# A change to a kernel

A Trainium2 kernel in Tile for eight cores. Each change is traced through the code before it is run; then its result is given, and at the end why.

## The inputs

From the reference program:

~~~python
kernel_name = 'mk_prb_d1_jaxref_r4_fc8c6e'
_drawn_inputs = setup_float32
def setup_float32(seed: int=0):
    np.random.seed(seed)
    _w = jnp.asarray
    def _L0_attn_setup():
        import jax, jax.numpy as jnp
        import numpy as np
        H = 16
        D_IN = 512
        D_H = D_IN // H
        key = jax.random.key(0)
        k1, k2, k3 = jax.random.split(key, 3)
        b, L = (2, 512)
        x = jax.random.normal(k1, (b, L, D_IN), dtype=jnp.float32)
        W_qkv = jax.random.normal(k2, (3 * D_IN, D_IN), dtype=jnp.float32) * D_IN ** (-0.5)
        W_o = jax.random.normal(k3, (D_IN, D_IN), dtype=jnp.float32) * D_IN ** (-0.5)
        return {'x': x, 'W_qkv': W_qkv, 'W_o': W_o}
    _L0_attn_in = _L0_attn_setup()
    def _L0_ffn_setup():
        import jax, jax.numpy as jnp
        import numpy as np
        EPS = 1e-06
        Q_B = 128.0
        def layer_norm(x):
            mean = jnp.mean(x, axis=-1, keepdims=True)
            var = jnp.var(x, axis=-1, keepdims=True)
            return (x - mean) / jnp.sqrt(var + EPS)
        def absmax_quant(x):
            gamma = jnp.max(jnp.abs(x), axis=-1, keepdims=True)
            x_hat = jnp.clip(x * Q_B / gamma, -Q_B + EPS, Q_B - EPS)
            return x_hat * gamma / Q_B
        def ternarize_weights(w):
            gamma = jnp.mean(jnp.abs(w))
            return jnp.sign(jnp.round(w / (gamma + EPS))) * gamma
        def bitlinear(x, w):
            xn = layer_norm(x)
            x_hat = xn + jax.lax.stop_gradient(absmax_quant(xn) - xn)
            w_hat = w + jax.lax.stop_gradient(ternarize_weights(w) - w)
            return jnp.einsum('bsd,od->bso', x_hat, w_hat)
        key = jax.random.key(0)
        k1, k2, k3 = jax.random.split(key, 3)
        B, S, D = (4, 512, 512)
        x = jax.random.normal(k1, (B, S, D), dtype=jnp.float32)
        w_fc = jax.random.normal(k2, (4 * D, D), dtype=jnp.float32) / np.sqrt(D)
        w_proj = jax.random.normal(k3, (D, 4 * D), dtype=jnp.float32) / np.sqrt(4 * D)
        return {'x': x, 'w_fc': w_fc, 'w_proj': w_proj}
    _L0_ffn_in = _L0_ffn_setup()
    _d = {'L0_attn_x': _L0_attn_in['x'], 'L0_attn_W_qkv': _L0_attn_in['W_qkv'], 'L0_attn_W_o': _L0_attn_in['W_o'], 'L0_ffn_w_fc': _L0_ffn_in['w_fc'], 'L0_ffn_w_proj': _L0_ffn_in['w_proj']}
    _x0 = _d['L0_attn_x']
    _d['L0_attn_x'] = jax.random.normal(jax.random.fold_in(jax.random.key(0), 1), (8, 1024, 512), dtype=_x0.dtype)
    del _x0
    return _d
def setup_float32(seed=0):
    import zlib
    import numpy as np
    out = dict(_drawn_inputs(seed))
    spreads = {}
    factors = {}
    for name, (base, spread) in spreads.items():
        noise = np.random.default_rng([zlib.crc32(name.encode()), seed]).standard_normal(out[name].shape)
        drawn = base * np.exp(spread * noise) if base else spread * noise
        out[name] = jnp.asarray(drawn.astype(out[name].dtype))
    for name, factor in factors.items():
        out[name] = (out[name] * factor).astype(out[name].dtype)
    return out
def setup_inputs():
    return {k: jnp.asarray(v).astype(jnp.bfloat16) for k, v in setup_float32(0).items()}
~~~

## The kernel

This version passes the check below.

~~~python
from contextlib import ExitStack
from concourse import bass, mybir
from concourse.libnrt import get_dma_mask_from_physical
from concourse.masks import make_identity
from concourse.replica_groups import CoreAddress, logical_to_physical_core_id
F32, BF16 = mybir.dt.float32, mybir.dt.bfloat16
AF, ALU, AX = mybir.ActivationFunctionType, mybir.AluOpType, mybir.AxisListType
ET = mybir.EngineType
ALL8 = [list(range(8))]
CORES = ("core_a", "core_b", "hbm")
def input_shard_spec():
    return {
        "L0_attn_x": (CORES, None, None),
        "L0_ffn_w_fc": (CORES, None),
        "L0_ffn_w_proj": (None, CORES),
    }
def route(arm, src, dst):
    base = arm.logical - arm.logical % 8
    s = logical_to_physical_core_id(base + src, arm.node_id_4)
    d = logical_to_physical_core_id(base + dst, arm.node_id_4)
    a = CoreAddress.from_physical(d)
    return a.pnc, a.rid, get_dma_mask_from_physical(s, d)
def kernel(tc, ins, outs):
    nc = tc.nc
    x, wqkv, wo = ins["L0_attn_x"], ins["L0_attn_W_qkv"], ins["L0_attn_W_o"]
    wfc, wproj, out = ins["L0_ffn_w_fc"], ins["L0_ffn_w_proj"], outs[0]
    S32 = 32 ** -0.5
    with (
        ExitStack() as stack,
        tc.sbuf_pool(name="per", bufs=1) as per,
        tc.sbuf_pool(name="ov", bufs=1) as ov,
        tc.sbuf_pool(name="wk", bufs=2) as wk,
        tc.psum_pool(name="ps", bufs=1) as ps,
        tc.psum_pool(name="pm", bufs=1) as pm,
        tc.tile_pool(name="dr", bufs=1, space=bass.MemoryType.DRAM) as dr,
        tc.manual_schedule(engines={ET.PE, ET.Activation, ET.DVE, ET.Pool, ET.SP}),
    ):
        x_sb = per.tile([128, 2, 4, 512], BF16, name="x_sb")
        xnT = per.tile([128, 4, 1024], BF16, name="xnT")
        s2b = per.tile([128, 1024], F32, name="s2b")
        woT = per.tile([128, 4, 512], BF16, name="woT")
        wfcA = per.tile([128, 8, 1024], BF16, name="wfcA")
        wpA = per.tile([128, 8, 1024], BF16, name="wpA")
        KT = per.tile([128, 12 * 342], BF16, name="KT")
        V33 = per.tile([128, 32, 4, 33], BF16, name="V33")
        O = per.tile([128, 8, 512], BF16, name="O")
        ident = per.tile([128, 128], BF16, name="ident")
        ones_b = per.tile([128, 128], BF16, name="ones_b")
        ones_f = per.tile([128, 128], F32, name="ones_f")
        mv = per.tile([128, 8, 2], F32, name="mv")
        r1 = per.tile([128, 8], F32, name="r1")
        nmr1 = per.tile([128, 8], F32, name="nmr1")
        s2 = per.tile([128, 8], F32, name="s2")
        s2p = per.tile([128, 2, 8], BF16, name="s2p")
        tmp8 = per.tile([128, 8], F32, name="tmp8")
        part = per.tile([128, 2], F32, name="part")
        partA = per.tile([128, 8, 2], F32, name="partA")
        psm = per.tile([128, 2], F32, name="psm")
        ngam = per.tile([128, 2], F32, name="ngam")
        thr = per.tile([128, 2], F32, name="thr")
        nthr = per.tile([128, 2], F32, name="nthr")
        eps5 = per.tile([128, 1], F32, name="eps5")
        m2 = per.tile([128, 4, 2], F32, name="m2")
        bq = per.tile([128, 4], F32, name="bq")
        negC = per.tile([128, 4], F32, name="negC")
        blk = per.tile([128, 4], BF16, name="blk")
        eps6 = per.tile([128, 1], F32, name="eps6")
        flag_i = per.tile([128, 1], mybir.dt.int32, name="flag_i")
        Rb = per.tile([128, 512], F32, name="Rb")
        off = [0]
        def early(shape, name, at=None):
            n = 2
            for s in shape[1:]:
                n *= s
            if at is not None:
                return ov.tile(shape, BF16, name=name, offset=at)
            t = ov.tile(shape, BF16, name=name, offset=off[0])
            off[0] += (n + 31) // 32 * 32
            return t
        wraw = early([128, 12, 512], "wraw")
        wT = early([128, 4, 1536], "wT")
        woraw = early([128, 4, 512], "woraw")
        wfraw = early([128, 2, 512], "wfraw")
        wpraw = early([128, 4, 256], "wpraw")
        QN = early([128, 12 * 342], "QN")
        Vc = early([128, 32, 128], "Vc")
        sqs = early([128, 2, 1024], "sq")
        vsb2 = [early([114, 1536], f"vsb{i}") for i in range(2)]
        wfT = early([128, 4, 256], "wfT", 0)
        wpT = early([128, 2, 512], "wpT", 2048)
        wfq = early([128, 1024], "wfq", 59424)
        wpq = early([128, 1024], "wpq", 61472)
        dg = early([128, 2, 8, 128], "dg", 8192)
        xr = x[0].rearrange("(jh p a) d -> jh p a d", jh=2, a=4)
        wr = wqkv.rearrange("(et p) d -> p et d", p=128)
        nc.sync.dma_start(out=x_sb[:, 0, 0:2], in_=xr[0, :, 0:2])
        nc.scalar.dma_start(out=x_sb[:, 0, 2:4], in_=xr[0, :, 2:4])
        nc.sync.dma_start(out=wraw[:, 0:4], in_=wr[:, 0:4])
        nc.scalar.dma_start(out=wraw[:, 4:8], in_=wr[:, 4:8])
        nc.sync.dma_start(out=wraw[:, 8:12], in_=wr[:, 8:12])
        nc.sync.dma_start(out=x_sb[:, 1], in_=xr[1])
        nc.sync.dma_start(out=wfraw[:], in_=wfc.rearrange("(k p) d -> p k d", p=128))
        nc.sync.dma_start(out=wpraw[:], in_=wproj.rearrange("(k p) f -> p k f", p=128))
        nc.sync.dma_start(out=woraw[:], in_=wo.rearrange("(k p) d -> p k d", p=128))
        nc.scalar.preload_act_table_set("natural_log_exp_and_others")
        make_identity(nc, ident[:])
        nc.vector.memset(ones_b[:], 1.0)
        nc.vector.memset(ones_f[:], 1.0)
        nc.vector.memset(eps5[:], 1e-5)
        nc.vector.memset(blk[:], 0.0)
        for b in range(4):
            nc.vector.memset(blk[32 * b : 32 * b + 32, b : b + 1], 1.0)
        nc.vector.memset(eps6[:], 1e-6)
        nc.vector.memset(V33[:, :, :, 32:33], 1.0)
        early_ps = [True]
        mi_n, s_n, s_bufs = [0], [0], [3]
        def big(shape=(128, 2, 512), dt=F32, name="s"):
            s_n[0] += 1
            return ps.tile(list(shape), dt, name=name, offset=4096 * (s_n[0] % s_bufs[0]))
        def mi(shape, dt, name):
            if early_ps[0]:
                mi_n[0] += 1
                k = mi_n[0] % 8
                if k < 6:
                    return ps.tile(shape, dt, name=name, offset=2048 * k)
                return pm.tile(shape, dt, name=name, tag=("ma", "mb")[k - 6], bufs=1)
            mi_n[0] += 1
            return pm.tile(shape, dt, name=name, tag=("ma", "mb")[mi_n[0] % 2], bufs=1)
        def mm(o, l, r, st, sp):
            nc.tensor.matmul(o, lhsT=l, rhs=r, start=st, stop=sp)
        def copy(eng, o, i):
            if eng is nc.scalar:
                nc.scalar.activation(o, i, AF.Copy)
            else:
                eng.tensor_copy(o, i)
        xn_tiles = {}
        def ln_stats(jh, a0):
            c = slice(4 * jh + a0, 4 * jh + a0 + 2)
            sts = [wk.tile([128, 6], F32, name="bst") for _ in range(2)]
            for i in range(2):
                nc.vector.bn_stats(sts[i][:], x_sb[:, jh, a0 + i])
            for i in range(2):
                nc.vector.bn_aggr(mv[:, 4 * jh + a0 + i], sts[i][:])
        def ln_rs(jh, a0):
            c = slice(4 * jh + a0, 4 * jh + a0 + 2)
            nc.scalar.activation(tmp8[:, c], mv[:, c, 1], AF.Ln, bias=eps5[:])
            nc.scalar.activation(r1[:, c], tmp8[:, c], AF.Exp, scale=-0.5)
        def ln_nmr(jh, a0):
            c = slice(4 * jh + a0, 4 * jh + a0 + 2)
            nc.vector.scalar_tensor_tensor(nmr1[:, c], mv[:, c, 0], -1.0, r1[:, c], ALU.mult, ALU.mult)
        def ln_apply(jh, a, eng):
            t = 4 * jh + a
            xn = wk.tile([128, 512], BF16, name="xn", bufs=4)
            if eng is nc.scalar:
                nc.scalar.activation(xn[:], x_sb[:, jh, a], AF.Identity, scale=r1[:, t : t + 1], bias=nmr1[:, t : t + 1])
            else:
                eng.tensor_scalar(xn[:], x_sb[:, jh, a], r1[:, t : t + 1], nmr1[:, t : t + 1], ALU.mult, ALU.add)
            xn_tiles[jh, a] = xn
        def ln2():
            nc.vector.tensor_tensor(s2[:], r1[:], r1[:], ALU.mult)
            nc.vector.tensor_tensor(s2[:], s2[:], mv[:, :, 1], ALU.mult)
            nc.scalar.activation(s2[:], s2[:], AF.Ln, bias=eps6[:])
            nc.scalar.activation(s2[:], s2[:], AF.Exp, scale=-0.5)
        def ln2b():
            nc.vector.tensor_copy(s2p[:, 0], s2[:])
            nc.vector.tensor_tensor(s2p[:, 1], s2[:], s2p[:, 0], ALU.subtract)
        def diag(k):
            i, c = k // 2, slice(4 * (k % 2), 4 * (k % 2) + 4)
            nc.vector.tensor_tensor(dg[:, i, c], ident[:].unsqueeze(1).to_broadcast([128, 4, 128]),
                                    s2p[:, i, c].unsqueeze(2).to_broadcast([128, 4, 128]), ALU.mult)
        def s2bc(jh):
            p = mi([128, 4, 128], F32, "pmb")
            for i in range(2):
                mm(p[:], ones_b[:], dg[:, i, 4 * jh : 4 * jh + 4], i == 0, i == 1)
            nc.vector.tensor_copy(s2b[:].rearrange("q (jh p a) -> q jh a p", jh=2, a=4)[:, jh], p[:])
        def xT(jh, a0, dst, engs, pool=None):
            p = mi([128, 2, 4, 128], BF16, "pmt")
            for i in range(2):
                for dc in range(4):
                    nc.tensor.transpose(p[:, i, dc], xn_tiles[jh, a0 + i][:, dc * 128 : dc * 128 + 128], ident[:])
            d = dst[:].rearrange("q dc (jh p a) -> q jh a dc p", jh=2, a=4)
            for i in range(2):
                copy(engs[i], d[:, jh, a0 + i], p[:, i])
        def wtrans(et0, eng):
            p = mi([128, 2, 4, 128], BF16, "pmw")
            for i in range(2):
                for dc in range(4):
                    nc.tensor.transpose(p[:, i, dc], wraw[:, et0 + i, dc * 128 : dc * 128 + 128], ident[:])
            copy(eng, wT[:].rearrange("q dc (et e) -> q et dc e", e=128)[:, et0 : et0 + 2], p[:])
        bounds = [0, 86, 171, 257, 342]
        qk_eng = [0]
        def qkproj(ch, et0, engs):
            t0, t1 = bounds[ch], bounds[ch + 1]
            n = t1 - t0
            p = mi([128, 2, 2, 86], F32, "pmq")
            for qk in range(2):
                for e in range(2):
                    for dc in range(4):
                        b = 341 * qk
                        mm(p[:, qk, e, :n], wT[:, dc, (et0 + e) * 128 : (et0 + e) * 128 + 128],
                           xnT[:, dc, b + t0 : b + t1], dc == 0, dc == 3)
            for qk, dst in ((0, QN), (1, KT)):
                d = dst[:].rearrange("q (t e) -> q e t", e=12)[:, et0 : et0 + 2, t0:t1]
                copy(engs[qk], d, p[:, qk, :, :n])
        def norms(ch):
            sq = sqs
            nm = wk.tile([128, 2], F32, name="nm", bufs=1)
            dq = wk.tile([128, 2, 128], BF16, name="dq", bufs=1)
            def n1():
                q, k = QN[:, 1024 * ch : 1024 * ch + 1024], KT[:, 4 + 1024 * ch : 1028 + 1024 * ch]
                nc.vector.tensor_tensor(sq[:, 0], q, q, ALU.mult)
                nc.vector.tensor_tensor(sq[:, 1], k, k, ALU.mult)
            def n2():
                p = mi([128, 2, 8, 4], F32, "pmn")
                for i in range(2):
                    for t in range(8):
                        mm(p[:, i, t], sq[:, i, 128 * t : 128 * t + 128], blk[:], True, True)
                nc.vector.tensor_reduce(nm[:], p[:].rearrange("p i t b -> p i (t b)"), AX.X, ALU.max)
                for i in range(2):
                    nc.vector.tensor_scalar(dq[:, i], ident[:], nm[:, i : i + 1], None, ALU.mult)
            def n3():
                p = mi([128, 2, 128], F32, "pmd")
                mm(p[:], ones_b[:], dq[:], True, True)
                nc.vector.tensor_reduce(m2[:, ch], p[:], AX.X, ALU.max)
                e = bq[:, ch : ch + 1]
                nc.vector.tensor_scalar(e, m2[:, ch, 0:1], m2[:, ch, 1:2], 1e-30, ALU.mult, ALU.add)
                nc.scalar.activation(e, e, AF.Ln)
                nc.scalar.activation(e, e, AF.Exp, scale=0.5)
            def n4():
                e = bq[:, ch : ch + 1]
                nc.vector.tensor_scalar(e, e, -1.02 * S32, 70.0, ALU.mult, ALU.add)
                nc.vector.tensor_scalar(negC[:, ch : ch + 1], e, 0.0, None, ALU.min)
                ready.add(ch)
                ksum(ch)
            return n1, n2, n3, n4
        def ksum(ch):
            k = KT[:, 4 + 1024 * ch : 1028 + 1024 * ch].rearrange("q (h j) -> q h j", h=4)
            t = wk.tile([128, 512], F32, name="u", bufs=4)[:].rearrange("q (h j) -> q h j", h=4)
            nc.gpsimd.tensor_tensor(t, k[:, :, 0:128], k[:, :, 128:256], ALU.add)
            n = 64
            while n:
                o = t[:, :, 0:n] if n > 1 else ks[:, 4 * ch : 4 * ch + 4].unsqueeze(2)
                nc.gpsimd.tensor_tensor(o, t[:, :, 0:n], t[:, :, n : 2 * n], ALU.add)
                n //= 2
        def safety():
            def s1():
                nc.vector.tensor_reduce(r32, ident[:].rearrange("p (g m) -> p m g", g=4), AX.X, ALU.add)
            def s2_():
                p = mi([32, 16], F32, "pmk")
                mm(p[:], r32, ks, True, True)
                nc.vector.tensor_copy(kq, p[:])
                nc.vector.tensor_tensor(kq, kq, kq, ALU.mult)
            def s3():
                p = mi([128, 4, 4], F32, "pml")
                mm(p[:], ones_f[0:32], kq, True, True)
                nc.vector.tensor_reduce(kk[:], p[:], AX.X, ALU.max)
                nc.vector.tensor_tensor(kk[:], kk[:], m2[:, :, 0], ALU.mult)
                nc.vector.tensor_scalar(kk[:], kk[:], 1e-30, None, ALU.add)
                nc.scalar.activation(kk[:], kk[:], AF.Ln)
                nc.scalar.activation(kk[:], kk[:], AF.Exp, scale=0.5)
            def s4():
                nc.vector.scalar_tensor_tensor(kk[:], kk[:], 1.03 * S32 / 1024, negC[:], ALU.mult, ALU.subtract)
                nc.vector.tensor_reduce(flag, kk[:], AX.X, ALU.max)
                nc.vector.tensor_scalar(flag, flag, 70.0, None, ALU.is_gt)
            def s5():
                with tc.collective(replica_groups=ALL8, shared_outs=[flags], sems=1) as cc:
                    (rv,) = cc.sems
                    inc = cc.remote_dma_broadcast_einops(flags, flag, remote_sem=rv, repeat="R p f -> S p R f")
                    cc.wait_inc(rv, inc, acquire=[flags])
            def s6():
                nc.vector.tensor_reduce(flag_i[:], flags.rearrange("p r f -> p f r"), AX.X, ALU.max)
            def s7():
                nonlocal unsafe
                unsafe = nc.values_load(flag_i[0:1, 0:1], min_val=0, max_val=1)
            return s1, s2_, s3, s4, s5, s6, s7
        unsafe = None
        r32, kq, ks = Rb[:, 0:32], Rb[0:32, 32:48], Rb[:, 64:80]
        kk, flag, flags = bq, psm[:, 0:1], partA[:].rearrange("p r f -> p (r f)")[:, 0:8].unsqueeze(2)
        ready = set()
        qd = {}
        QR = {}
        def qstore(ch):
            t = dr.tile([128, 1024], BF16, name=f"qd{ch}")
            nc.sync.dma_start(out=t[:], in_=QN[:, 1024 * ch : 1024 * ch + 1024])
            qd[ch] = t
        def qload(ch, qc):
            t = per.tile([128, 2, 1024], BF16, name="QR", bufs=4)
            src = qd[ch][:].rearrange("(a d) j -> d a j", a=4)
            for rg in range(4):
                nc.sync.dma_start(out=t[32 * rg : 32 * rg + 32], in_=src[:, 2 * qc : 2 * qc + 2])
            QR[ch, qc] = t
        vd = dr.tile([342, 1536], BF16, name="vd")
        vsbs = {}
        def vproj(vt, ec, eng=None):
            if ec == 0:
                vsbs[vt] = vsb2[vt % 2]
            p = mi([114, 512], F32, "pmv")
            tk = 682 + 114 * vt
            for dc in range(4):
                mm(p[:], xnT[:, dc, tk : tk + 114], wT[:, dc, ec * 512 : ec * 512 + 512], dc == 0, dc == 3)
            copy(eng or nc.vector, vsbs[vt][:, ec * 512 : ec * 512 + 512], p[:])
            if ec == 2:
                nc.sync.dma_start(out=vd[114 * vt : 114 * vt + 114], in_=vsbs[vt][:])
                h0, h1 = ((0, 10), (10, 20), (20, 32))[vt]
                vf = vd[:].flatten()[1024 : 1024 + 16384 * 32].rearrange("(hh p e) -> p hh e", p=128, e=128)
                nc.sync.dma_start(out=Vc[:, h0:h1], in_=vf[:, h0:h1])
                nc.gpsimd.tensor_copy(V33[:, h0:h1, :, 0:32], Vc[:, h0:h1].rearrange("q h (b d) -> q h b d", b=4))
        Pt = {}
        def step(segs):
            P = per.tile([128, 4, 512], BF16, name="P", bufs=6)
            w = 512 // len(segs)
            h0 = segs[0][1]
            for pair in range(2):
                s = big()
                for n, (c, h, half) in enumerate(segs):
                    q = QR[h // 4, min(c, 1)]
                    jq = 256 * (h % 4) + (128 if c == 3 else 0)
                    j = 4 + 256 * h + 128 * half
                    for i in range(2):
                        b = 2 * pair + i
                        sl = slice(32 * b, 32 * b + 32)
                        rhs = q[sl, :, jq : jq + 256] if c == 0 else q[sl, (0, 0, 1, 1)[c], jq : jq + w]
                        mm(s[:, i, n * w : n * w + w], KT[sl, j : j + 128], rhs, True, True)
                nc.scalar.activation(P[:, 2 * pair : 2 * pair + 2], s[:], AF.Exp, scale=S32, bias=negC[:, h0 // 4 : h0 // 4 + 1])
            for n, (c, h, half) in enumerate(segs):
                Pt[c, h, half] = (P, n * w, w)
        tiles_of = {0: (0, 1, 2, 3), 1: (4, 5), 2: (6,), 3: (7,)}
        def pv(c, hs):
            ts = tiles_of[c]
            p = mi([128, 4, 33], F32, "pmo")
            n = 0
            for h in hs:
                for i in range(len(ts)):
                    for half in range(2):
                        P, o, w = Pt[c, h, half]
                        for b in range(4):
                            mm(p[:, n], P[:, b, o + 128 * i : o + 128 * i + 128], V33[:, 2 * h + half, b],
                               half == 0 and b == 0, half == 1 and b == 3)
                    n += 1
            rl = wk.tile([128, 4, 1], F32, name="rl")
            nc.vector.reciprocal(rl[:, :n], p[:, :n, 32:33])
            if len(hs) == 1:
                o, q, l = O[:, ts[0] : ts[0] + n, 32 * hs[0] : 32 * hs[0] + 32], p[:, :n, 0:32], rl[:, :n]
            else:
                o = O[:, ts[0], 32 * hs[0] : 32 * hs[0] + 32 * n].rearrange("q (h d) -> q h d", h=n)
                q, l = p[:, :n, 0:32], rl[:, :n]
            nc.vector.tensor_tensor(o, q, l.to_broadcast([128, n, 32]), ALU.mult)
        hT = None
        def ffn1(ft, t2):
            r, k = ft // 2, ft % 2
            p = mi([128, 512], F32, "pmf")
            for dc in range(4):
                mm(p[:], wfcA[:, r, dc * 256 + 128 * k : dc * 256 + 128 * k + 128], xnT[:, dc, 512 * t2 : 512 * t2 + 512], dc == 0, dc == 3)
            nc.vector.tensor_tensor(hT[:, t2, ft], p[:], s2b[:, 512 * t2 : 512 * t2 + 512], ALU.mult)
        AA, VV = (nc.scalar, nc.scalar), (nc.vector, nc.vector)
        S_, V_ = nc.scalar, nc.vector
        p = mi([128, 128], F32, "warm")
        for _ in range(44):
            mm(p[:], ones_b[:], ones_b[:], True, True)
        ln_stats(0, 0)
        ln_rs(0, 0)
        ln_stats(0, 2)
        ln_rs(0, 2)
        ln_nmr(0, 0)
        ln_apply(0, 0, V_)
        ln_apply(0, 1, V_)
        ln_nmr(0, 2)
        ln_apply(0, 2, V_)
        ln_apply(0, 3, S_)
        wtrans(0, S_)
        xT(0, 0, xnT, AA)
        wtrans(2, S_)
        xT(0, 2, xnT, VV)
        wtrans(4, V_)
        wtrans(6, S_)
        ln_stats(1, 0)
        ln_stats(1, 2)
        qkproj(0, 0, AA)
        qkproj(0, 2, AA)
        wtrans(8, S_)
        qkproj(0, 4, AA)
        wtrans(10, S_)
        ln_rs(1, 0)
        ln_rs(1, 2)
        ln_nmr(1, 0)
        ln_nmr(1, 2)
        for a in range(4):
            ln_apply(1, a, (nc.gpsimd, V_)[a % 2])
        qkproj(0, 6, VV)
        qkproj(0, 8, AA)
        qkproj(0, 10, VV)
        qstore(0)
        qload(0, 0)
        n1, n2, n3, n4 = norms(0)
        n1()
        qkproj(1, 0, AA)
        qkproj(1, 2, AA)
        n2()
        qkproj(1, 4, AA)
        n3()
        xT(1, 0, xnT, AA)
        n4()
        xT(1, 2, xnT, AA)
        qkproj(1, 6, VV)
        qkproj(1, 8, VV)
        for i, raw in enumerate((wfraw, wpraw)):
            pos = wk.tile([128, 1024], BF16, name="pos", bufs=1)
            nc.scalar.activation(pos[:], raw[:].rearrange("q a b -> q (a b)"), AF.Abs, accum_out=part[:, i : i + 1])
        def g_exchange():
            with tc.collective(replica_groups=ALL8, shared_outs=[partA[:]], sems=1) as cc:
                (rv,) = cc.sems
                inc = cc.remote_dma_broadcast_einops(partA[:], part[:], remote_sem=rv, repeat="R p f -> S p R f")
                cc.wait_inc(rv, inc, acquire=[partA[:]])
        g_exchange()
        def fc_trans():
            p = mi([128, 4, 2, 128], BF16, "pmx")
            for k in range(2):
                for dc in range(4):
                    nc.tensor.transpose(p[:, dc, k], wfraw[:, k, dc * 128 : dc * 128 + 128], ident[:])
            nc.vector.tensor_copy(wfT[:].rearrange("q dc (k f) -> q dc k f", k=2), p[:])
            p = mi([128, 2, 4, 128], BF16, "pmy")
            for k in range(2):
                for oc in range(4):
                    nc.tensor.transpose(p[:, k, oc], wpraw[:, oc, k * 128 : k * 128 + 128], ident[:])
            nc.vector.tensor_copy(wpT[:].rearrange("q k (oc o) -> q k oc o", oc=4), p[:])
        def gamma():
            nc.vector.tensor_reduce(psm[:], partA[:].rearrange("p r f -> p f r"), AX.X, ALU.add)
        def gamma2():
            p = mi([128, 2], F32, "pmg")
            mm(p[:], ones_f[:], psm[:], True, True)
            nc.vector.tensor_scalar(ngam[:], p[:], -(2.0 ** -20), None, ALU.mult)
            nc.vector.tensor_scalar(thr[:], ngam[:], -0.5, 0.5e-6, ALU.mult, ALU.add)
            nc.vector.tensor_scalar(nthr[:], thr[:], -1.0, None, ALU.mult)
        def ternary(i):
            raw, q, dst = ((wfT, wfq, wfcA), (wpT, wpq, wpA))[i]
            flat = raw[:].rearrange("q a b -> q (a b)")
            pos = wk.tile([128, 1024], BF16, name="pos", bufs=1)
            if i == 0:
                nc.vector.tensor_scalar(pos[:], flat, thr[:, i : i + 1], None, ALU.is_gt)
                nc.vector.scalar_tensor_tensor(q[:], flat, nthr[:, i : i + 1], pos[:], ALU.is_lt, ALU.subtract)
            else:
                nc.gpsimd.tensor_scalar(pos[:], flat, thr[:, i : i + 1], None, ALU.is_gt)
                nc.gpsimd.tensor_scalar(q[:], flat, nthr[:, i : i + 1], None, ALU.is_lt)
                nc.gpsimd.tensor_tensor(q[:], q[:], pos[:], ALU.subtract)
            with tc.collective(replica_groups=ALL8, shared_outs=[dst[:]], sems=1) as cc:
                (rv,) = cc.sems
                inc = cc.remote_dma_broadcast_einops(dst[:], q[:], remote_sem=rv, repeat="R p f -> S p R f")
                cc.wait_inc(rv, inc, acquire=[dst[:]])
        def wo_trans(k0):
            if True:
                p = mi([128, 2, 4, 128], BF16, "pmz")
                for i in range(2):
                    for dc in range(4):
                        nc.tensor.transpose(p[:, i, dc], woraw[:, k0 + i, dc * 128 : dc * 128 + 128], ident[:])
                nc.vector.tensor_copy(woT[:].rearrange("q dc (k e) -> q k dc e", k=4)[:, k0 : k0 + 2], p[:])
        early_ps[0] = False
        fills = []
        F = lambda c, f: fills.append((c, f))
        def norm_items(ch):
            n1, n2, n3, n4 = norms(ch)
            return [(0, n1), (400, n2), (100, n3), (0, lambda: None), (0, n4)]
        def mix(*cols):
            n = max(map(len, cols))
            for i in range(n):
                for c in cols:
                    if i < len(c):
                        F(*c[i])
        QI = lambda ch: [(750, lambda i=i: qkproj(ch, 2 * i, VV)) for i in range(6)]
        VI = lambda vt: [(1050, lambda ec=ec: vproj(vt, ec)) for ec in range(3)]
        SL = lambda ch: [(0, lambda: (qstore(ch), qload(ch, 0)))]
        for ec in range(3):
            F(0, lambda ec=ec: vproj(0, ec, V_))
        F(*QI(1)[5])
        F(1100, fc_trans)
        F(0, lambda: (qstore(1), qload(1, 0)))
        mix(QI(2), norm_items(1) + [(0, gamma)])
        F(100, gamma2)
        F(0, lambda: (qstore(2), qload(2, 0)))
        mix(VI(1), [(0, lambda: ternary(0)), (0, lambda: None), (0, lambda: ternary(1))])
        mix(QI(3), norm_items(2), [(0, ln2), (0, lambda: None), (0, ln2b)] + [(0, lambda k=k: diag(k)) for k in range(3)])
        F(0, lambda: diag(3))
        F(0, lambda: (qstore(3), qload(3, 0)))
        F(600, lambda: s2bc(0))
        F(600, lambda: s2bc(1))
        mix(VI(2), norm_items(3), [(450, lambda: wo_trans(0)), (450, lambda: wo_trans(2))])
        def start_late():
            nonlocal hT
            hT = ov.tile([128, 2, 16, 512], BF16, name="hT", offset=0)
        F(0, start_late)
        F(0, lambda: late_tiles())
        F(0, lambda: rsum1())
        for t2 in range(2):
            for ft in range(16):
                F(1050, lambda ft=ft, t2=t2: ffn1(ft, t2))
        done = [0.0]
        def run_fill(target):
            while fills and done[0] < target:
                c, f = fills.pop(0)
                done[0] += c
                f()
        stepsA = [[(0, h, half)] for h in range(16) for half in range(2)]
        stepsB = [[(1, h, 0), (1, h, 1)] for h in range(16)]
        for c in (2, 3):
            stepsB += [[(c, h + i, half) for i in range(2) for half in range(2)] for h in range(0, 16, 2)]
        pend = []
        def after(segs):
            hs = [h for c, h, half in segs if half == 1]
            if hs:
                pend.append((segs[0][0], hs))
        gel, timed, now = [False, 0], [], [0]
        def gelu():
            gel[:] = True, now[0]
            for jh in range(2):
                for g in range(4):
                    v = hT[:, jh, 4 * g : 4 * g + 4]
                    nc.scalar.activation(v, v, AF.Gelu, scale=ngam[:, 0:1])
            nc.scalar.preload_act_table_set("natural_log_exp_and_others")
        st_sb = per.tile([128, 8, 2], F32, name="st_sb")
        sc = per.tile([128, 8], F32, name="sc")
        nmu = per.tile([128, 8], F32, name="nmu")
        def late_tiles():
            nonlocal t2b, h2s, hs2
            t2b = ov.tile([128, 8, 512], BF16, name="t2b", offset=32768)
            hs2 = ov.tile([128, 8, 512], BF16, name="hs2", offset=40960)
            h2s = ov.tile([128, 16, 512], BF16, name="h2", offset=51200)
        t2b = h2s = hs2 = None
        def h_tok(ft, jh, a):
            return hT[:, jh, ft, a:512:4]
        def scratch(jh):
            if jh == 0:
                return h2s[:], hs2[:]
            return wfcA[:].rearrange("q r (k o) -> q (r k) o", k=2), xnT[:].rearrange("q d (k o) -> q (d k) o", k=2)
        def sum_items(jh, eng):
            sm, v, A = scratch(jh)[1], hT[:, jh], eng.tensor_tensor
            return [
                lambda: A(sm[:, 0:4], v[:, 0:4], v[:, 4:8], ALU.add),
                lambda: A(sm[:, 4:8], v[:, 8:12], v[:, 12:16], ALU.add),
                lambda: A(sm[:, 0:4], sm[:, 0:4], sm[:, 4:8], ALU.add),
            ]
        def sq_items(jh, eng):
            sq, A = scratch(jh)[0], nc.vector.tensor_tensor
            its = []
            for k in range(0, 16, 2):
                v = hT[:, jh, k : k + 2]
                its.append(lambda k=k, v=v: eng.tensor_tensor(sq[:, k : k + 2], v, v, ALU.mult))
            for n in (8, 4):
                for g in range(0, n, 2):
                    its.append(lambda g=g, n=n: A(sq[:, g : g + 2], sq[:, g : g + 2], sq[:, n + g : n + g + 2], ALU.add))
            return its
        def stats(jh):
            p = mi([128, 4, 2], F32, "pms")
            for a in range(4):
                sq, sm = scratch(jh)
                for i, t in enumerate((sm, sq)):
                    for g in range(4):
                        mm(p[:, a, i : i + 1], t[:, g, a:512:4], ones_b[:, 0:1], g == 0, g == 3)
            nc.vector.tensor_scalar(st_sb[:, 4 * jh : 4 * jh + 4], p[:], 1.0 / 2048, None, ALU.mult)
        def stats_fin2(jh):
            c = slice(4 * jh, 4 * jh + 4)
            mu, ms = st_sb[:, c, 0], st_sb[:, c, 1]
            t = tmp8[:, c]
            nc.vector.tensor_scalar(nmu[:, c], mu, -1.0, None, ALU.mult)
            nc.vector.tensor_tensor(t, mu, mu, ALU.mult)
            nc.vector.tensor_tensor(t, ms, t, ALU.subtract)
            nc.vector.tensor_scalar(t, t, 0.0, None, ALU.max)
            nc.scalar.activation(t, t, AF.Ln, bias=eps6[:])
            nc.scalar.activation(sc[:, c], t, AF.Exp, scale=-0.5)
        def stats_fin3(jh):
            c = slice(4 * jh, 4 * jh + 4)
            nc.vector.tensor_scalar(sc[:, c], sc[:, c], ngam[:, 1:2], None, ALU.mult)
            st_ok.add(jh)
        def rsum1():
            v = wpA[:].rearrange("q r (k o) -> q (r k) o", k=2)
            w = hs2[:]
            nc.gpsimd.tensor_tensor(w, v[:, 0:8], v[:, 8:16], ALU.add)
            for n in (4, 2, 1):
                nc.gpsimd.tensor_tensor(w[:, 0:n], w[:, 0:n], w[:, n : 2 * n], ALU.add)
        def rsum2():
            p = mi([128, 512], F32, "pmr")
            mm(p[:], ones_b[:], hs2[:, 0], True, True)
            nc.vector.tensor_copy(Rb[:], p[:])
        yp = {}
        ysb = {}
        def open_acc():
            s_bufs[0] = 2
        def ffn2(t, part_, k):
            a, jh = t // 2, t % 2
            if part_ == 0:
                yp[t] = ps.tile([128, 512], F32, name="yp", offset=8192 + 2048 * k)[:]
            p = yp[t]
            for ft in range(4 * part_, 4 * part_ + 4):
                mm(p, h_tok(ft, jh, a), wpA[:, ft // 2, (ft % 2) * 512 : (ft % 2) * 512 + 512], ft == 0, ft == 15)
            if part_ == 3:
                c = 4 * jh + a
                u = s2b[:, 256 * t : 256 * t + 512] if t in (0, 2) else wk.tile([128, 512], F32, name="u", bufs=4)[:]
                yp[t] = u
                if jh in st_ok:
                    comb(t, p)
                else:
                    nc.vector.tensor_copy(u, p)
                    raw.append(t)
        st_ok, raw = set(), []
        def comb_raw(jh):
            for t in [t for t in raw if t % 2 == jh][:1]:
                raw.remove(t)
                comb(t)
        def comb(t, src=None):
            a, jh = t // 2, t % 2
            c, u = 4 * jh + a, yp[t]
            nc.vector.scalar_tensor_tensor(u, Rb[:], nmu[:, c : c + 1], u if src is None else src, ALU.mult, ALU.add)
            merge(t, lambda o, base: nc.vector.scalar_tensor_tensor(o, u, sc[:, c : c + 1], base, ALU.mult, ALU.add), ("f",))
            yp[t] = None
        parts = {t: set() for t in range(8)}
        def merge(t, add, got):
            a, jh = t // 2, t % 2
            base = t2b[:, t] if parts[t] else x_sb[:, jh, a]
            parts[t].update(got)
            add(t2b[:, t], base)
            if len(parts[t]) == 5:
                send(t)
        oTs = {}
        def otrans(t, d0, d1):
            p = mi([128, 4, 128], BF16, "pmot")
            for dc in range(d0, d1):
                nc.tensor.transpose(p[:, dc], O[:, t, dc * 128 : dc * 128 + 128], ident[:])
            oT = wk.tile([128, 4, 128], BF16, name="oT", bufs=3)
            nc.vector.tensor_copy(oT[:, d0:d1], p[:, d0:d1])
            oTs[t] = oT
        def last_op(t, pv_):
            oT = oTs[t]
            pv_()
            q = mi([128, 512], F32, "pmop")
            for dc in range(3):
                mm(q[:], oT[:, dc], woT[:, dc], dc == 0, False)
            otrans(t, 3, 4)
            mm(q[:], oTs[t][:, 3], woT[:, 3], False, True)
            merge(t, lambda o, base: nc.vector.tensor_tensor(o, q[:], base, ALU.add), range(4))
        def oproj(t, d0, d1):
            a, jh = t // 2, t % 2
            oT = oTs[t]
            q = mi([128, 512], F32, "pmop")
            for dc in range(d0, d1):
                mm(q[:], oT[:, dc], woT[:, dc], dc == d0, dc == d1 - 1)
            merge(t, lambda o, base: nc.vector.tensor_tensor(o, q[:], base, ALU.add), range(d0, d1))
        def send(t):
            a, jh = t // 2, t % 2
            rv, g = col.sems[t + 8 * redo], (gd2 if redo else gd)
            for arm in tc.SwitchCoreId([ET.Pool, ET.SP], n=128):
                me = arm.logical % 8
                if me:
                    pnc, rid, mask = route(arm, me, 0)
                    col.remote_dma(g[t, me], t2b[:, t], remote_sem=rv, pid=pnc, routing_id=rid, dma_engine_mask=mask)
                else:
                    col.wait_entry_barrier(synchronizes=[])
                    nc.sync.dma_start(out=o_t[a, jh, 0], in_=t2b[:, t])
                    n = sum(bin(route(arm, q, 0)[2]).count("1") for q in range(1, 8))
                    col.wait_inc(rv, n, acquire=[g[t, 1:8]])
                    nc.sync.dma_start(out=o_t[a, jh, 1:8], in_=g[t, 1:8])
        redo = False
        gd2 = nc.dram_tensor("gath2", [8, 8, 128, 512], BF16)
        gd = nc.dram_tensor("gath", [8, 8, 128, 512], BF16)
        o_t = out.rearrange("r (jh p a) d -> a jh r p d", jh=2, a=4)
        col = None
        def open_gather():
            nonlocal col
            col = stack.enter_context(tc.collective(replica_groups=ALL8, shared_outs=[gd[:], gd2[:]], sems=16))
        def OP(t, d0=0, d1=4):
            F(100 * (d1 - d0), lambda: otrans(t, d0, d1))
            F(262 * (d1 - d0), lambda: oproj(t, d0, d1))
        s1, s2_, s3, s4, s5, s6, s7 = safety()
        at = len(fills) - 17
        for i, f in enumerate((s1, s2_, s3, s4, s5, lambda: None, lambda: None, lambda: None, lambda: None, lambda: None, lambda: None, s6, lambda: None, s7)):
            fills.insert(at + 2 * i, (0, f))
        F(300, rsum2)
        F(0, gelu)
        F(0, open_acc)
        F(0, open_gather)
        F(0, lambda: [f() for f in sum_items(0, nc.gpsimd)])
        def first_pair():
            for pt in range(4):
                for a in range(2):
                    ffn2(2 * a, pt, a)
        for t in range(5):
            if t < 4:
                F(250, lambda t=t: otrans(t, 0, 4))
            if t > 0:
                F(1050, lambda t=t: oproj(t - 1, 0, 4))
        F(0, lambda: [f() for f in sq_items(0, nc.vector)[:8]])
        F(8400, first_pair)
        F(0, lambda: [f() for f in sq_items(0, nc.vector)[8:]])
        F(0, lambda: make_sides())
        order = [(2, 0), (3, 0), (0, 1), (1, 1), (2, 1), (3, 1)]
        ops = []
        for n, (a, jh) in enumerate(order):
            ops += [(1050, lambda t=2 * a + jh, pt=pt, n=n: ffn2(t, pt, n % 2)) for pt in range(4)]
        side = []
        def make_sides():
            st = lambda jh: [(0, lambda: (stats(jh), stats_fin2(jh))), (2000, lambda: None), (0, lambda: stats_fin3(jh))]
            cb = lambda jh: [(1300, lambda: comb_raw(jh))]
            side.extend(st(0) + cb(0) * 3)
            sides.extend(side)
            g = gel[1]
            sq, sm = sq_items(1, nc.gpsimd)[:4] + sq_items(1, nc.vector)[4:], sum_items(1, nc.gpsimd)
            for k in range(4):
                timed.append((g + 1 + k, sq[k]))
                timed.append((g + 2 + k // 2, sq[4 + k]))
            for k in range(2):
                timed.append((g + 5, sm[k]))
            for k in range(6):
                timed.append((g + 5 + k // 2, sq[8 + k]))
            A = nc.vector.tensor_tensor
            for k in (0, 2):
                s = scratch(1)[1]
                timed.append((g + 8, lambda k=k, s=s: A(s[:, k : k + 2], s[:, k : k + 2], s[:, 4 + k : 6 + k], ALU.add)))
            timed.append((g + 9, lambda: (sides.extend(st(1) + cb(1) * 4))))
        for it in ops:
            F(*it)
        sides = []
        def run_side(budget):
            while sides and budget > 0:
                c, f = sides.pop(0)
                budget -= c
                f()
        GEL = 13500
        tot = sum(c for c, _ in fills)
        rate = (tot + 1000 - GEL) / 64
        done[0] = 0.0
        steps = stepsA + stepsB
        def early(i, t):
            if i == {4: 49, 5: 50, 6: 57}[t]:
                fills.insert(0, (0, lambda: otrans(t, 0, 4)))
            if i == {4: 50, 5: 51, 6: 58}[t]:
                fills.insert(0, (0, lambda: oproj(t, 0, 4)))
        for i, segs in enumerate(steps):
            c, h = segs[0][:2]
            while (h // 4, min(c, 1)) not in QR or h // 4 not in ready:
                if c:
                    qload(h // 4, 1)
                else:
                    cc, f = fills.pop(0)
                    done[0] += cc
                    f()
            g0 = gel[0]
            step(segs)
            run_fill(rate * (i + 1) + GEL * g0)
            while pend and i >= 5:
                pv(*pend.pop(0))
            run_side(1500)
            now[0] = i + 1
            for it in [it for it in timed if it[0] <= i]:
                timed.remove(it)
                it[1]()
            after(segs)
            for t in (4, 5, 6):
                early(i, t)
        run_fill(1e18)
        while len(pend) > 1:
            pv(*pend.pop(0))
        otrans(7, 0, 3)
        assert not timed
        run_side(1e18)
        last_op(7, lambda: pv(*pend.pop(0)))
        assert not raw and all(len(p) == 5 for p in parts.values())
        def safe_rows(t):
            a, jh = t // 2, t % 2
            for h in range(16):
                ch = h // 4
                q = QS[ch]
                j, jq = 4 + 256 * h, 256 * (h % 4) + 128 * jh
                s = [big() for _ in range(2)]
                for b in range(4):
                    sl = slice(32 * b, 32 * b + 32)
                    mm(s[b // 2][:, b % 2, 0:256], q[sl, a % 2, jq : jq + 128], KT[sl, j : j + 256], True, True)
                rl = wk.tile([128, 4, 1], F32, name="rl")[:].rearrange("p a b -> p (a b)")
                mx, nb = rl[:, 0:2], rl[:, 2:3]
                for i in range(2):
                    nc.vector.tensor_reduce(mx[:, i : i + 1], s[i][:, :, 0:256], AX.XY, ALU.max)
                nc.vector.tensor_reduce(nb, mx, AX.X, ALU.max)
                nc.vector.tensor_scalar(nb, nb, -S32, None, ALU.mult)
                P = per.tile([128, 4, 512], BF16, name="P", bufs=6)
                for i in range(2):
                    nc.scalar.activation(P[:, 2 * i : 2 * i + 2, 0:256], s[i][:, :, 0:256], AF.Exp, scale=S32, bias=nb)
                p = mi([128, 4, 2, 128], BF16, "pmu")
                for b in range(4):
                    for half in range(2):
                        nc.tensor.transpose(p[:, b, half], P[:, b, 128 * half : 128 * half + 128], ident[:])
                PT = per.tile([128, 4, 512], BF16, name="P", bufs=6)
                pt = PT[:, :, 0:256].rearrange("q b (i k) -> q b i k", i=2)
                nc.vector.tensor_copy(pt, p[:])
                p = mi([128, 33], F32, "pmo")
                for b in range(4):
                    for half in range(2):
                        mm(p[:], pt[:, b, half], V33[:, 2 * h + half, b], b + half == 0, b + half == 4)
                nc.vector.reciprocal(rl[:, 3:4], p[:, 32:33])
                nc.vector.tensor_tensor(O[:, t, 32 * h : 32 * h + 32], p[:, 0:32], rl[:, 3:4].to_broadcast([128, 32]), ALU.mult)
        redo = True
        with tc.If(unsafe != 0):
            for qc in range(2):
                for ch in range(4):
                    qload(ch, qc)
                QS = [QR[ch, qc] for ch in range(4)]
                for t in range(4 * qc, 4 * qc + 4):
                    safe_rows(t)
                    parts[t] = set()
                    for k in range(4):
                        ffn2(t, k, t % 2)
                    otrans(t, 0, 4)
                    oproj(t, 0, 4)
        stack.close()
~~~

## The check

Each version is built for the chip and then run in the instruction-level simulator with its race detector on. The run must end, and the outputs must be finite and agree with the reference within bounds. A version can fail by a data race, a semaphore race, a deadlock, NaN or inf, wrong values, a read of memory that it has not written, or a refusal by the build. The simulator fills memory that was never written with NaN and refuses most reads of bytes that still belong to an earlier tile. Tile gives a tile its slot at its first write; tiles of one tag take their slots in the order in which the code first writes them, while other ready work may be reordered; a deadlock over slots is found when the kernel is built.

## Change 1, to the kernel above

~~~diff
--- before.py
+++ after.py
@@ -112,7 +112,7 @@
             nc.vector.memset(blk[32 * b : 32 * b + 32, b : b + 1], 1.0)
         nc.vector.memset(eps6[:], 1e-6)
         nc.vector.memset(V33[:, :, :, 32:33], 1.0)
-        early_ps = [True]
+        early_ps, one = [True], [False]
         mi_n, s_n, s_bufs = [0], [0], [3]
         def big(shape=(128, 2, 512), dt=F32, name="s"):
             s_n[0] += 1
@@ -125,7 +125,7 @@
                     return ps.tile(shape, dt, name=name, offset=2048 * k)
                 return pm.tile(shape, dt, name=name, tag=("ma", "mb")[k - 6], bufs=1)
             mi_n[0] += 1
-            return pm.tile(shape, dt, name=name, tag=("ma", "mb")[mi_n[0] % 2], bufs=1)
+            return pm.tile(shape, dt, name=name, tag="mb" if one[0] else ("ma", "mb")[mi_n[0] % 2], bufs=1)
         def mm(o, l, r, st, sp):
             nc.tensor.matmul(o, lhsT=l, rhs=r, start=st, stop=sp)
         def copy(eng, o, i):
@@ -582,11 +582,11 @@
         yp = {}
         ysb = {}
         def open_acc():
-            s_bufs[0] = 2
+            one[0] = True
         def ffn2(t, part_, k):
             a, jh = t // 2, t % 2
             if part_ == 0:
-                yp[t] = ps.tile([128, 512], F32, name="yp", offset=8192 + 2048 * k)[:]
+                yp[t] = pm.tile([128, 512], F32, name="yp", tag="ma", bufs=1)[:] if k == 0 else big()[:, 0]
             p = yp[t]
             for ft in range(4 * part_, 4 * part_ + 4):
                 mm(p, h_tok(ft, jh, a), wpA[:, ft // 2, (ft % 2) * 512 : (ft % 2) * 512 + 512], ft == 0, ft == 15)
@@ -692,7 +692,7 @@
         order = [(2, 0), (3, 0), (0, 1), (1, 1), (2, 1), (3, 1)]
         ops = []
         for n, (a, jh) in enumerate(order):
-            ops += [(1050, lambda t=2 * a + jh, pt=pt, n=n: ffn2(t, pt, n % 2)) for pt in range(4)]
+            ops += [(1050, lambda t=2 * a + jh, pt=pt, n=n: ffn2(t, pt, 0)) for pt in range(4)]
         side = []
         def make_sides():
             st = lambda jh: [(0, lambda: (stats(jh), stats_fin2(jh))), (2000, lambda: None), (0, lambda: stats_fin3(jh))]
@@ -759,7 +759,9 @@
         otrans(7, 0, 3)
         assert not timed
         run_side(1e18)
+        one[0] = False
         last_op(7, lambda: pv(*pend.pop(0)))
+        one[0] = True
         assert not raw and all(len(p) == 5 for p in parts.values())
         def safe_rows(t):
             a, jh = t // 2, t % 2
@@ -803,7 +805,7 @@
                     safe_rows(t)
                     parts[t] = set()
                     for k in range(4):
-                        ffn2(t, k, t % 2)
+                        ffn2(t, k, 0)
                     otrans(t, 0, 4)
                     oproj(t, 0, 4)
         stack.close()
~~~

### Trace

1. The diff, hunk by hunk.
   - `early_ps, one = [True], [False]`: adds a Python flag.
   - `mi`: once early mode is over, the tag is "mb" while `one[0]` is set, otherwise alternating "ma"/"mb".
   - `open_acc`: sets `one[0]` and no longer sets `s_bufs[0] = 2`, so `big` keeps rotating over offsets 0, 4096, 8192.
   - `ffn2`: `yp` moves from `ps` offset 8192 + 2048k to `pm` tag "ma" (k == 0) or to half of a `big()` tile (k == 1).
   - `ops`: always k = 0.
   - Tail: `one` is False around `last_op`, then True.
   - Redo branch: k = 0.

2. PSUM space. `ps` spans 3 × 4096 = 12288 bytes, which is banks 0 to 5. `pm` has two tags of one 2048-byte buffer, banks 6 and 7. That is 16384 bytes, all eight banks, as before. The new "ma" tile is [128, 512] F32, 2048 bytes, and earlier tiles of that tag already reach that size ("pmf", "pmv"). No growth.

3. Is the new operand legal? `big()[:, 0]` of [128, 2, 512] is [128, 512] F32 at byte 0 of a slot at a multiple of 4096, so it is exactly one bank. A matmul of N = 512 into one bank is legal. `h_tok(ft, jh, a)` gives 128 stationary columns and the `wpA` slice 512 moving columns, both untouched. The second half of the `big` tile is never written, and the copy reads only p, the first half. No unwritten read.

4. Do two `yp` tiles ever want "ma" at once? `first_pair` runs pt = 0: `ffn2(0, 0, 0)` takes "ma", `ffn2(2, 0, 1)` takes `big`. For pt = 1 and 2 it reuses `yp[0]` and `yp[2]`. At pt = 3, `nc.vector.tensor_copy(u, p)` empties each, since `st_ok` is still empty: `make_sides` is queued after `first_pair`. The u's are `s2b[:, 0:512]` and `s2b[:, 512:1024]`, as before. The whole function is one fill, so no `step` and hence no other `big()` lies inside it. The next `big` takes the following slot, and the one that returns to this offset is three calls later, after the copy in program order.

5. In `ops`, tiles t = 4, 6, 1, 3, 5, 7 come in sequence, four parts each. Part 0 of t = 6 is first written after part 3 of t = 4 has emitted `tensor_copy(u, p)` or `comb(t, p)`. The latter reads p as `src` in its first instruction; its second uses only u. So each "ma" tile's last reader is emitted before the next one's first write. Middle trip t = 1 and last trip t = 7 follow the same pattern.

6. Can any `mi` call land in "ma" while a `yp` is open across several fills? Between parts of `ops` come `step` (banks 0 to 5), `pv`, `otrans`, `oproj` and `stats`. All of those after `open_acc` see `one[0]` True and get "mb". `open_acc` is queued before the `otrans`/`oproj` fills and `first_pair`, so no `yp` exists earlier. The accumulation matters here: the Trainium skill's PSUM page says a second group's `first_mm` clears the has_written bits of the bank. The "ma" bank holds one group at a time, so the parts with `ft == 0` False keep adding.

7. Does a single "mb" slot deadlock? That needs two "mb" tiles live at once in program order.
   - `pv`: p, its matmuls, reciprocal, multiply; then finished.
   - `otrans`: p, transposes, copy into `oT`; finished.
   - `oproj`: q, matmuls, merge; finished.
   - `stats`: p over four a, then one `tensor_scalar`; finished.
   - `s2_`, `s3` and `rsum2` are queued ahead of `open_acc` and still alternate.

   None calls `mi` while holding a tile. `last_op` is the exception, handled next.

8. `last_op(7, ...)`: `pv_()` takes tag X, `q` takes Y, `otrans(t, 3, 4)` takes the next while `q` is still open. With "mb" only, this would wait on itself: the last write to `q` stands behind the transpose. The line `one[0] = False` before it restores alternation, so the tags run X, Y, X whatever the parity. pv's tile is finished before the transpose, `q` stays alone in Y. X or Y is "ma", and `run_fill(1e18)` has already traced all `ffn2` fills, with `assert not raw` confirming each was combined. PE order is pv, three matmuls, transpose, last matmul; DVE order is pv's ops, copy, merge. Every edge points backward.

9. `otrans(7, 0, 3)` and `run_side(1e18)` run with `one` True: `otrans(7, 0, 3)` takes one "mb" tile, evacuated on the spot. The first `last_op` tile then waits on a finished reader if it draws "mb".

10. Three `big` slots now instead of two during the late steps. Two pairs per step run i, i+1, with the slot index mod 3. `first_pair`'s extra call shifts the phase by one only. A slot's release depends on the Exp in `step` or, for `first_pair`, the DVE copy. Is there an overlap left with an old 8192 tile? The only former occupant, `yp`, has left that region, so the removed exclusion is no longer needed.

11. Redo branch: `s = [big() for _ in range(2)]` takes two of three slots. "pmu" is copied to `pt` before "pmo" starts, both in "mb" with `one` True. Then `ffn2(t, k, 0)` holds "ma" over four calls with no `mi` between, ends in `comb`, since `st_ok` holds both jh, and `otrans`/`oproj` use "mb". All eight t pass the same way; for t = 0 and 2, u is again `s2b`.

12. Bank collisions: "ma" is written by PE and read by DVE on the one tile, and ordinary tile dependencies order those. ACT reads only `big` banks, and its tiles are separate from `yp`'s except by slot reuse, which waits for release.

13. Fill costs, list positions and the count of sends are unchanged, so `rate`, `timed` entries and the `early` insertions fall at the same steps. The gather semaphores keep their indices.

14. Weighing. No suspicion stayed open. The riskiest spot is the nested `mi` inside `last_op`, closed by `one[0] = False`; next is the "ma" accumulator across fills, closed by the tag choice "mb" in `mi`. The `big()[:, 0]` half is confined to one fill. The forecast is that the version passes.

Verdict before the run: it passes the check (chance of passing: 93 in 100).

### Result

The version passed the check.

## Why change 1 passed

A near version deadlocked:

~~~text
concourse.bass_interp.DeadlockException: Deadlock detected!
Tile pmot_5123 (needed by I-5124, InstMatmult from kernel.py::625) is waiting for a slot of tag 'mb' of pool 'pm' (bufs=1); all of that tag's slots are held by pmop_5119.
If the tiles on a line above must be live at the same time, raise bufs= for their tag or give some of them another tag.
Core 0, ins I-5126, InstTensorCopy from kernel.py::627 deadlocked waiting for instruction I-5124, InstMatmult from kernel.py::625 to complete in instruction I-5126
Core 0, ins I-5127, InstMatmult from kernel.py::130 deadlocked waiting for instruction I-5126, InstTensorCopy from kernel.py::627 to complete in instruction I-5127
[cut]
~~~

From that version to this one:

~~~diff
--- before.py
+++ after.py
@@ -760,5 +760,7 @@
         assert not timed
         run_side(1e18)
+        one[0] = False
         last_op(7, lambda: pv(*pend.pop(0)))
+        one[0] = True
         assert not raw and all(len(p) == 5 for p in parts.values())
         def safe_rows(t):
~~~

After `open_acc`, `one[0]` sends every `mi` tile to tag "mb" with bufs=1, so "ma" can hold the `yp` accumulator. That works wherever a helper finishes its tile before asking for another.

`last_op` does not: it writes `q` ("pmop"), then calls `otrans(t, 3, 4)`, which writes "pmot", and only afterwards issues `mm(q[:], oTs[t][:, 3], woT[:, 3], False, True)` and the merge that reads `q`. Two tiles must be live together. `one[0] = False` before the call brings the alternation back, so "pmop" and "pmot" fall on different tags. "ma" is free by then, because `run_fill(1e18)` has emitted every `ffn2` that comes before the redo branch.

The near version lacks only the two `one[0]` lines. Its message says `pmot_5123` waits for the "mb" slot held by `pmop_5119`. The slot is freed only after the last matmul on `q`, which needs the copy in `otrans`, which needs the transpose that waits for the slot. The message lists this chain: I-5124, then I-5126, then I-5127.

The rule comes from the code (bufs=1, one tag) and the message. `one[0] = True` afterwards keeps `mi` off "ma" in the redo branch, where `ffn2` holds it over four calls; what happens without that line is not run.

On a chip. No chip run of this version is shown, and a pass in the simulator leaves that open.

The trace in hindsight. The forecast was right. Step 8 decided it: it found the two live tiles in `last_op` and the flag line that separates them, and the near version's deadlock confirms its claim about "mb" only. Step 7, "None calls `mi` while holding a tile", excepts `last_op` in its next sentence, so it stands. Step 10 is false in "The only former occupant, `yp`": with `s_bufs` at [3], `big()` also used offset 8192 before `open_acc`, and the early `mi` tiles used that 4096-byte region at k = 4 and 5 (offsets 8192 and 10240). Its outcome holds, since slot reuse waits for release. Step 12 is false as worded in "ACT reads only `big` banks": in the early phase `wtrans(6, S_)` and `qkproj(0, 8, AA)` have ACT copy out of `mi` tiles in "mb" and "ma". After `open_acc` the sentence is true, and tile dependencies and slot releases order the early reads, so its outcome holds too. The pass settles the doubts over the single "mb" slot and the shared "ma" bank for this build and simulator.

To carry over. When a change narrows a rotating PSUM tag to one single-buffer slot, look for every helper that requests a second tile of that tag before the last use of its first, nested calls included.
